# Start-up of the lagged one-hot fill on the tensor engine in the graph-attention stage

A Trainium2 kernel in raw Bass, reviewed for correctness before it was run.

## The reference

~~~python
import numpy as np
import jax
import jax.numpy as jnp
def _softmax(x, axis=-1):
    return jax.nn.softmax(x, axis=axis)
def _gelu(x):
    return jax.nn.gelu(x, approximate=True)
def _silu(x):
    return jax.nn.silu(x)
def _sigmoid(x):
    return jax.nn.sigmoid(x)
def _layernorm(x, axis=-1, eps=1e-05):
    m = jnp.mean(x, axis=axis, keepdims=True)
    v = jnp.var(x, axis=axis, keepdims=True)
    return (x - m) / jnp.sqrt(v + eps)
def _scatter_add(tgt, idx, src, axis=0):
    return tgt.at[idx].add(src)
def _segment_sum(src, seg, n):
    return jax.ops.segment_sum(src, seg, n)
kernel_name = 'mk_gnn_resnorm_d4_gnn_r16_fadf27'
def setup_inputs(seed: int=0):
    np.random.seed(seed)
    _w = jnp.asarray
    def _rec_inputs():
        import jax
        import jax.numpy as jnp
        _gk = jax.random.key(seed)
        x = -8.776e-05 + 1 * jax.random.normal(jax.random.fold_in(_gk, 1), (6250, 128), jnp.float32)
        _s = jax.random.randint(jax.random.fold_in(_gk, 2), (50000,), 0, 6250, jnp.int32)
        _d = jax.random.randint(jax.random.fold_in(_gk, 3), (50000,), 0, 6250, jnp.int32)
        _loop = jnp.arange(6250, dtype=jnp.int32)
        src = jnp.concatenate([_s, _d, _loop])
        dst = jnp.concatenate([_d, _s, _loop])
        _o = jnp.argsort(dst, stable=True)
        src = src[_o]
        dst = dst[_o]
        edge_attr_16 = 0.000254156 + 0.999948 * jax.random.normal(jax.random.fold_in(_gk, 12), (106250, 16), jnp.float32)
        edge_attr_3 = 0.000844983 + 0.999762 * jax.random.normal(jax.random.fold_in(_gk, 13), (106250, 3), jnp.float32)
        edge_weight = jax.random.uniform(jax.random.fold_in(_gk, 15), (106250,), jnp.float32, 0.0, 0.999999)
        edge_weight1 = jax.random.uniform(jax.random.fold_in(_gk, 16), (106250, 1), jnp.float32, 0.0, 5.99999)
        return (x, src, dst, edge_attr_16, edge_attr_3, edge_weight, edge_weight1)
    x, src, dst, edge_attr_16, edge_attr_3, edge_weight, edge_weight1 = _rec_inputs()
    def _L0_gnn_setup():
        import jax, jax.numpy as jnp
        import numpy as np
        import math
        N = 2500
        E = 40000
        HID = 128
        H = 8
        HD = HID // H
        CUTOFF = 5.0
        LN_EPS = 1e-05
        def _linear_params(key, out_d, in_d):
            k1, k2 = jax.random.split(key)
            s = 1.0 / np.sqrt(in_d)
            W = jax.random.uniform(k1, (out_d, in_d), minval=-s, maxval=s, dtype=jnp.float32)
            b = jax.random.uniform(k2, (out_d,), minval=-s, maxval=s, dtype=jnp.float32)
            return (W, b)
        key = jax.random.key(seed)
        ks = jax.random.split(key, 12)
        x = jax.random.normal(ks[0], (N, HID), dtype=jnp.float32)
        edge_index = jax.random.randint(ks[1], (2, E), 0, N, dtype=jnp.int64)
        edge_vec = jax.random.normal(ks[2], (E, 3), dtype=jnp.float32)
        edge_length = jax.random.uniform(ks[3], (E, 1), dtype=jnp.float32) * 6.0
        Wq, bq = _linear_params(ks[4], HID, HID)
        Wk, bk = _linear_params(ks[5], HID, HID)
        Wv, bv = _linear_params(ks[6], HID, HID)
        We1, be1 = _linear_params(ks[7], HID, 1)
        We2, be2 = _linear_params(ks[8], H, HID)
        Wo, bo = _linear_params(ks[9], HID, HID)
        ln_g = jnp.ones((HID,), jnp.float32)
        ln_b = jnp.zeros((HID,), jnp.float32)
        return {'x': x, 'edge_vec': edge_vec, 'edge_length': edge_length, 'Wq': Wq, 'bq': bq, 'Wk': Wk, 'bk': bk, 'Wv': Wv, 'bv': bv, 'We1': We1, 'be1': be1, 'We2': We2, 'be2': be2, 'Wo': Wo, 'bo': bo, 'ln_g': ln_g, 'ln_b': ln_b, 'edge_index': edge_index}
    _L0_gnn_all = _L0_gnn_setup()
    _L0_gnn_in = {k: v for k, v in _L0_gnn_all.items() if k in ('Wq', 'bq', 'Wk', 'bk', 'Wv', 'bv', 'We1', 'be1', 'We2', 'be2', 'Wo', 'bo', 'ln_g', 'ln_b')}
    del _L0_gnn_all
    def _L1_gnn_setup():
        import jax, jax.numpy as jnp
        import numpy as np
        N_NODES = 6250
        N_EDGES = 100000
        IN_DIM = 128
        HEADS = 4
        OUT_C = 32
        NEG_SLOPE = 0.2
        key = jax.random.key(seed)
        ks = jax.random.split(key, 8)
        x = jax.random.normal(ks[0], (N_NODES, IN_DIM), dtype=jnp.float32)
        s = float(np.sqrt(2.0 / (IN_DIM + HEADS * OUT_C)))
        W_l = jax.random.normal(ks[1], (IN_DIM, HEADS * OUT_C), dtype=jnp.float32) * s
        b_l = jnp.zeros((HEADS * OUT_C,), dtype=jnp.float32)
        W_r = jax.random.normal(ks[2], (IN_DIM, HEADS * OUT_C), dtype=jnp.float32) * s
        b_r = jnp.zeros((HEADS * OUT_C,), dtype=jnp.float32)
        att = jax.random.normal(ks[3], (HEADS, OUT_C), dtype=jnp.float32) * float(np.sqrt(2.0 / (HEADS + OUT_C)))
        bias = jnp.zeros((HEADS * OUT_C,), dtype=jnp.float32)
        src = jax.random.randint(ks[4], (N_EDGES,), 0, N_NODES, dtype=jnp.int64)
        dst = jax.random.randint(ks[5], (N_EDGES,), 0, N_NODES, dtype=jnp.int64)
        dst = jnp.where(dst == src, (dst + 1) % N_NODES, dst)
        return {'x': x, 'W_l': W_l, 'b_l': b_l, 'W_r': W_r, 'b_r': b_r, 'att': att, 'bias': bias, 'src': src, 'dst': dst}
    _L1_gnn_all = _L1_gnn_setup()
    _L1_gnn_in = {k: v for k, v in _L1_gnn_all.items() if k in ('W_l', 'b_l', 'W_r', 'b_r', 'att', 'bias')}
    del _L1_gnn_all
    def _L2_gnn_setup():
        import jax, jax.numpy as jnp
        import numpy as np
        N_NODES = 3125
        N_EDGES = 50000
        IN_C = 128
        OUT_C = 128
        EDGE_F = 16
        NEG_SLOPE = 0.2
        BN_EPS = 1e-05
        key = jax.random.key(seed)
        ks = jax.random.split(key, 8)
        x = jax.random.normal(ks[0], (N_NODES, IN_C), dtype=jnp.float32)
        edge_index = jax.random.randint(ks[1], (2, N_EDGES), 0, N_NODES, dtype=jnp.int64)
        edge_attr = jax.random.normal(ks[2], (N_EDGES, EDGE_F), dtype=jnp.float32)
        W = jax.random.normal(ks[3], (IN_C, OUT_C), dtype=jnp.float32) / np.sqrt(IN_C)
        att_src = jax.random.normal(ks[4], (OUT_C,), dtype=jnp.float32) / np.sqrt(OUT_C)
        att_dst = jax.random.normal(ks[5], (OUT_C,), dtype=jnp.float32) / np.sqrt(OUT_C)
        bias = jnp.zeros((OUT_C,), dtype=jnp.float32)
        gamma = jnp.ones((OUT_C,), dtype=jnp.float32)
        beta = jnp.zeros((OUT_C,), dtype=jnp.float32)
        return {'x': x, 'edge_index': edge_index, 'edge_attr': edge_attr, 'W': W, 'att_src': att_src, 'att_dst': att_dst, 'bias': bias, 'gamma': gamma, 'beta': beta}
    _L2_gnn_all = _L2_gnn_setup()
    _L2_gnn_in = {k: v for k, v in _L2_gnn_all.items() if k in ('W', 'att_src', 'att_dst', 'bias', 'gamma', 'beta')}
    del _L2_gnn_all
    def _L3_gnn_setup():
        import jax, jax.numpy as jnp
        import numpy as np
        N, E, D = (6250, 100000, 128)
        def _graph_conv(h, src, dst, Wr, br, Ws, ew=None):
            m = h[src]
            if ew is not None:
                m = m * ew[:, None]
            agg = jax.ops.segment_sum(m, dst, num_segments=h.shape[0])
            return agg @ Wr + br + h @ Ws
        key = jax.random.key(seed)
        ks = jax.random.split(key, 10)
        x = jax.random.normal(ks[0], (N, D), dtype=jnp.float32)
        edge_index = jax.random.randint(ks[1], (2, E), 0, N, dtype=jnp.int64)
        edge_weight = jax.random.uniform(ks[2], (E,), dtype=jnp.float32)
        s = 1.0 / np.sqrt(D)
        Wr0 = jax.random.uniform(ks[3], (D, D), jnp.float32, -s, s)
        br0 = jax.random.uniform(ks[4], (D,), jnp.float32, -s, s)
        Ws0 = jax.random.uniform(ks[5], (D, D), jnp.float32, -s, s)
        Wr1 = jax.random.uniform(ks[6], (D, D), jnp.float32, -s, s)
        br1 = jax.random.uniform(ks[7], (D,), jnp.float32, -s, s)
        Ws1 = jax.random.uniform(ks[8], (D, D), jnp.float32, -s, s)
        return {'x': x, 'edge_index': edge_index, 'edge_weight': edge_weight, 'Wr0': Wr0, 'br0': br0, 'Ws0': Ws0, 'Wr1': Wr1, 'br1': br1, 'Ws1': Ws1}
    _L3_gnn_all = _L3_gnn_setup()
    _L3_gnn_in = {k: v for k, v in _L3_gnn_all.items() if k in ('Wr0', 'br0', 'Ws0', 'Wr1', 'br1', 'Ws1')}
    del _L3_gnn_all
    return {'x': x, 'src': src, 'dst': dst, 'edge_attr_16': edge_attr_16, 'edge_attr_3': edge_attr_3, 'edge_weight': edge_weight, 'edge_weight1': edge_weight1, 'L0_gnn_Wq': _L0_gnn_in['Wq'], 'L0_gnn_bq': _L0_gnn_in['bq'], 'L0_gnn_Wk': _L0_gnn_in['Wk'], 'L0_gnn_bk': _L0_gnn_in['bk'], 'L0_gnn_Wv': _L0_gnn_in['Wv'], 'L0_gnn_bv': _L0_gnn_in['bv'], 'L0_gnn_We1': _L0_gnn_in['We1'], 'L0_gnn_be1': _L0_gnn_in['be1'], 'L0_gnn_We2': _L0_gnn_in['We2'], 'L0_gnn_be2': _L0_gnn_in['be2'], 'L0_gnn_Wo': _L0_gnn_in['Wo'], 'L0_gnn_bo': _L0_gnn_in['bo'], 'L0_gnn_ln_g': _L0_gnn_in['ln_g'], 'L0_gnn_ln_b': _L0_gnn_in['ln_b'], 'L1_gnn_W_l': _L1_gnn_in['W_l'], 'L1_gnn_b_l': _L1_gnn_in['b_l'], 'L1_gnn_W_r': _L1_gnn_in['W_r'], 'L1_gnn_b_r': _L1_gnn_in['b_r'], 'L1_gnn_att': _L1_gnn_in['att'], 'L1_gnn_bias': _L1_gnn_in['bias'], 'L2_gnn_W': _L2_gnn_in['W'], 'L2_gnn_att_src': _L2_gnn_in['att_src'], 'L2_gnn_att_dst': _L2_gnn_in['att_dst'], 'L2_gnn_bias': _L2_gnn_in['bias'], 'L2_gnn_gamma': _L2_gnn_in['gamma'], 'L2_gnn_beta': _L2_gnn_in['beta'], 'L3_gnn_Wr0': _L3_gnn_in['Wr0'], 'L3_gnn_br0': _L3_gnn_in['br0'], 'L3_gnn_Ws0': _L3_gnn_in['Ws0'], 'L3_gnn_Wr1': _L3_gnn_in['Wr1'], 'L3_gnn_br1': _L3_gnn_in['br1'], 'L3_gnn_Ws1': _L3_gnn_in['Ws1']}
def reference(x, src, dst, edge_attr_16, edge_attr_3, edge_weight, edge_weight1, L0_gnn_Wq, L0_gnn_bq, L0_gnn_Wk, L0_gnn_bk, L0_gnn_Wv, L0_gnn_bv, L0_gnn_We1, L0_gnn_be1, L0_gnn_We2, L0_gnn_be2, L0_gnn_Wo, L0_gnn_bo, L0_gnn_ln_g, L0_gnn_ln_b, L1_gnn_W_l, L1_gnn_b_l, L1_gnn_W_r, L1_gnn_b_r, L1_gnn_att, L1_gnn_bias, L2_gnn_W, L2_gnn_att_src, L2_gnn_att_dst, L2_gnn_bias, L2_gnn_gamma, L2_gnn_beta, L3_gnn_Wr0, L3_gnn_br0, L3_gnn_Ws0, L3_gnn_Wr1, L3_gnn_br1, L3_gnn_Ws1):
    import jax
    import jax.numpy as jnp
    def _L0_gnn_ref(x, edge_vec, edge_length, Wq, bq, Wk, bk, Wv, bv, We1, be1, We2, be2, Wo, bo, ln_g, ln_b, edge_index):
        import jax, jax.numpy as jnp
        import numpy as np
        import math
        N = 2500
        E = 40000
        HID = 128
        H = 8
        HD = HID // H
        CUTOFF = 5.0
        LN_EPS = 1e-05
        def _linear_params(key, out_d, in_d):
            k1, k2 = jax.random.split(key)
            s = 1.0 / np.sqrt(in_d)
            W = jax.random.uniform(k1, (out_d, in_d), minval=-s, maxval=s, dtype=jnp.float32)
            b = jax.random.uniform(k2, (out_d,), minval=-s, maxval=s, dtype=jnp.float32)
            return (W, b)
        row, col = (edge_index[0], edge_index[1])
        n = x.shape[0]
        q = (x @ Wq.T + bq).reshape(n, H, HD)
        k = (x @ Wk.T + bk).reshape(n, H, HD)
        v = (x @ Wv.T + bv).reshape(n, H, HD)
        attn = jnp.einsum('ehd,ehd->eh', q[row], k[col]) / math.sqrt(HD)
        edge_bias = jax.nn.silu(edge_length @ We1.T + be1) @ We2.T + be2
        attn = attn + edge_bias
        cut = 0.5 * (jnp.cos(edge_length * math.pi / CUTOFF) + 1.0)
        cut = cut * (edge_length < CUTOFF).astype(jnp.float32)
        attn = attn * cut
        attn_exp = jnp.exp(attn - jnp.max(attn, axis=0, keepdims=True))
        attn_sum = jax.ops.segment_sum(attn_exp, row, num_segments=n)
        attn = attn_exp / (attn_sum[row] + 1e-08)
        out = jax.ops.segment_sum(attn[:, :, None] * v[col], row, num_segments=n)
        out = out.reshape(n, HID) @ Wo.T + bo
        h = x + out
        mu = jnp.mean(h, axis=-1, keepdims=True)
        var = jnp.mean(jnp.square(h - mu), axis=-1, keepdims=True)
        return (h - mu) / jnp.sqrt(var + LN_EPS) * ln_g + ln_b
    def _L1_gnn_ref(x, W_l, b_l, W_r, b_r, att, bias, src, dst):
        import jax, jax.numpy as jnp
        import numpy as np
        N_NODES = 6250
        N_EDGES = 100000
        IN_DIM = 128
        HEADS = 4
        OUT_C = 32
        NEG_SLOPE = 0.2
        N = x.shape[0]
        H, C = att.shape
        x_l = (x @ W_l + b_l).reshape(N, H, C)
        x_r = (x @ W_r + b_r).reshape(N, H, C)
        loop = jnp.arange(N, dtype=src.dtype)
        s = jnp.concatenate([src, loop])
        d = jnp.concatenate([dst, loop])
        m = x_l[s] + x_r[d]
        m = jnp.where(m >= 0, m, NEG_SLOPE * m)
        e = jnp.einsum('ehc,hc->eh', m, att)
        seg_max = jax.ops.segment_max(e, d, num_segments=N)
        e = jnp.exp(e - seg_max[d])
        denom = jax.ops.segment_sum(e, d, num_segments=N)
        alpha = e / denom[d]
        out = jax.ops.segment_sum(alpha[:, :, None] * x_l[s], d, num_segments=N)
        return out.reshape(N, H * C) + bias
    def _L2_gnn_ref(x, edge_index, edge_attr, W, att_src, att_dst, bias, gamma, beta):
        import jax, jax.numpy as jnp
        import numpy as np
        N_NODES = 3125
        N_EDGES = 50000
        IN_C = 128
        OUT_C = 128
        EDGE_F = 16
        NEG_SLOPE = 0.2
        BN_EPS = 1e-05
        N = x.shape[0]
        h = x @ W
        loops = jnp.broadcast_to(jnp.arange(N, dtype=edge_index.dtype)[None, :], (2, N))
        ei = jnp.concatenate([edge_index, loops], axis=1)
        src, dst = (ei[0], ei[1])
        a_src = h @ att_src
        a_dst = h @ att_dst
        e = jax.nn.leaky_relu(a_src[src] + a_dst[dst], NEG_SLOPE)
        m = jax.ops.segment_max(e, dst, num_segments=N)
        ex = jnp.exp(e - m[dst])
        denom = jax.ops.segment_sum(ex, dst, num_segments=N)
        alpha = ex / denom[dst]
        out = jax.ops.segment_sum(alpha[:, None] * h[src], dst, num_segments=N) + bias
        mean = jnp.mean(out, axis=0)
        var = jnp.mean((out - mean) ** 2, axis=0)
        y = (out - mean) * jax.lax.rsqrt(var + BN_EPS) * gamma + beta
        return jax.nn.relu(y)
    def _L3_gnn_ref(x, edge_index, edge_weight, Wr0, br0, Ws0, Wr1, br1, Ws1):
        import jax, jax.numpy as jnp
        import numpy as np
        N, E, D = (6250, 100000, 128)
        def _graph_conv(h, src, dst, Wr, br, Ws, ew=None):
            m = h[src]
            if ew is not None:
                m = m * ew[:, None]
            agg = jax.ops.segment_sum(m, dst, num_segments=h.shape[0])
            return agg @ Wr + br + h @ Ws
        src, dst = (edge_index[0], edge_index[1])
        h = jax.nn.relu(_graph_conv(x, src, dst, Wr0, br0, Ws0, edge_weight))
        h = jax.nn.relu(_graph_conv(h, src, dst, Wr1, br1, Ws1))
        return h
    edge_index = jnp.stack([src, dst])
    x = _layernorm(x + _L0_gnn_ref(x, edge_attr_3, edge_weight1, L0_gnn_Wq, L0_gnn_bq, L0_gnn_Wk, L0_gnn_bk, L0_gnn_Wv, L0_gnn_bv, L0_gnn_We1, L0_gnn_be1, L0_gnn_We2, L0_gnn_be2, L0_gnn_Wo, L0_gnn_bo, L0_gnn_ln_g, L0_gnn_ln_b, edge_index), axis=-1)
    x = _layernorm(x + _L1_gnn_ref(x, L1_gnn_W_l, L1_gnn_b_l, L1_gnn_W_r, L1_gnn_b_r, L1_gnn_att, L1_gnn_bias, src, dst), axis=-1)
    x = _layernorm(x + _L2_gnn_ref(x, edge_index, edge_attr_16, L2_gnn_W, L2_gnn_att_src, L2_gnn_att_dst, L2_gnn_bias, L2_gnn_gamma, L2_gnn_beta), axis=-1)
    x = _layernorm(x + _L3_gnn_ref(x, edge_index, edge_weight, L3_gnn_Wr0, L3_gnn_br0, L3_gnn_Ws0, L3_gnn_Wr1, L3_gnn_br1, L3_gnn_Ws1), axis=-1)
    return x
_drawn_inputs = setup_inputs
def setup_inputs(seed=0):
    import zlib
    import numpy as np
    out = dict(_drawn_inputs(seed))
    spreads = {'L0_gnn_ln_g': (1.0, 0.2),
     'L0_gnn_ln_b': (0.0, 0.1),
     'L1_gnn_b_l': (0.0, 0.1),
     'L1_gnn_b_r': (0.0, 0.391),
     'L1_gnn_bias': (0.0, 0.1),
     'L2_gnn_bias': (0.0, 2.0),
     'L2_gnn_gamma': (1.0, 0.2),
     'L2_gnn_beta': (0.0, 0.1)}
    factors = {'edge_weight1': 200.0,
     'L0_gnn_Wq': 193.854,
     'L0_gnn_bq': 200.0,
     'L0_gnn_Wk': 200.0,
     'L0_gnn_bk': 200.0,
     'L0_gnn_We1': 200.0,
     'L0_gnn_be1': 200.0,
     'L0_gnn_We2': 200.0,
     'L0_gnn_be2': 64.0,
     'L3_gnn_br1': 7.166,
     'L0_gnn_Wv': 32.927,
     'L0_gnn_bv': 64.0,
     'L0_gnn_Wo': 26.051}
    for name, (base, spread) in spreads.items():
        noise = np.random.default_rng([zlib.crc32(name.encode()), seed]).standard_normal(out[name].shape)
        drawn = base * np.exp(spread * noise) if base else spread * noise
        out[name] = jnp.asarray(drawn.astype(out[name].dtype))
    for name, factor in factors.items():
        out[name] = (out[name] * factor).astype(out[name].dtype)
    return out
~~~

## The kernel before

This version deadlocked:

~~~text
DeadlockException: Deadlock detected!
simulate(): machine quiescent with 23 timeline(s) still parked — deadlock:
  core 0 I-15240: parked on DeviceAcquire { device: Engine { engine: PE, component: WAIT_STAGE }, role: OTHER, parts: DeviceParts { mask: 65535, mode: 0 } }
  core 0 I-15240: parked on SemWait { wait: SyncWait { sync_type: semaphore, id: 122, ant_name: Some("attend1_rel8_in0"), wait_mode: sem_ge_imm, wait_value: Some(16), wait_reg: None }, receive_overhead_ns: 29 }
  core 0 I-15241: parked on DeviceAcquire { device: Engine { engine: PE, component: WAIT_STAGE }, role: OTHER, parts: DeviceParts { mask: 65535, mode: 0 } }
  core 0 I-15244: parked on DeviceAcquire { device: Engine { engine: PE, component: WAIT_STAGE }, role: OTHER, parts: DeviceParts { mask: 65535, mode: 0 } }
  core 0 I-19866: parked on SemWait { wait: SyncWait { sync_type: semaphore, id: 134, ant_name: Some("attend1_expanded"), wait_mode: sem_ge_imm, wait_value: Some(3), wait_reg: None }, receive_overhead_ns: 8 }
  core 0 I-19868: parked on DeviceAcquire { device: Engine { engine: Activation, component: WAIT_STAGE }, role: OTHER, parts: DeviceParts { mask: 65535, mode: 0 } }
  core 0 I-19870: parked on DeviceAcquire { device: Engine { engine: Activation, component: WAIT_STAGE }, role: OTHER, parts: DeviceParts { mask: 65535, mode: 0 } }
[cut]
~~~

Parts that the change does not touch are left out, as marked.

~~~python
from contextlib import ExitStack, contextmanager
import concourse.bass as bass
from concourse import mybir
P = 128
N = 6250
E = 106250
D = 128
NB = 50
NP = NB * P
G = 7
R = 126
W = G * P
T = R * G
EP = T * P
SLOTS = 3
CB = 5
CG = 9
NCH = R // CG
CT = CG * G
RING = 19
LAG = 15
NC = NB // CB
assert EP >= E + N and NP >= N + P and R % SLOTS == 0 and R % 2 == 0 and NC * CB == NB and NC % 2 == 0
H0, H1 = 8, 4
HB = 50
BIG = 1e30
LN_EPS = 1e-5
CUTOFF = 5.0
ALU = mybir.AluOpType
ACT = mybir.ActivationFunctionType
AX = mybir.AxisListType
# ... lines 32 to 35 left out
class Stage:
    def __init__(self, nc, name, stack):
        self.nc, self.name, self.stack, self.sems = nc, name, stack, []
    def sem(self, name):
        s = self.nc.alloc_semaphore(f"{self.name}_{name}")
        self.sems.append(s)
        return s
    def sb(self, name, shape, dt=F32):
        return self.stack.enter_context(self.nc.sbuf_tensor(f"{self.name}_{name}", shape, dt))
    def ps(self, name, shape, dt=F32):
        return self.stack.enter_context(self.nc.psum_tensor(f"{self.name}_ps_{name}", shape, dt))
# ... lines 47 to 79 left out
class Order:
    def __init__(self, nc, name, keep, by_tile):
        self.name, self.by_tile = name, by_tile
        self.payload = nc.dram_tensor(f"payload_{name}", [EP, 4], F32).ap()
        self.base_dram = nc.dram_tensor(f"base_{name}", [1, R * 8], I32).ap()
        self.rel_rows = nc.dram_tensor(f"rel_rows_{name}", [R, 8, P], BF16).ap()
        sb = lambda n, s, dt=F32: keep.enter_context(nc.sbuf_tensor(f"{name}_{n}", s, dt))
# ... lines 87 to 90 left out
        if by_tile:
            self.rel_flat = nc.dram_tensor(f"rel_flat_{name}", [R, W], BF16).ap()
            self.flags = nc.dram_tensor(f"flags_{name}", [T, 4, P], F32).ap()
# ... lines 94 to 99 left out
def constants(nc, keep):
# ... lines 101 to 103 left out
    sb = lambda n, s, dt=F32: keep.enter_context(nc.sbuf_tensor(f"const_{n}", s, dt))
# ... lines 105 to 559 left out
def fold_attention(nc, raw, wide, att, att_wide, h_raw, h_wide, att_src, att_dst):
    C = D // H1
# ... lines 562 to 1009 left out
                    dve.wait_ge(fetched[s], (16 * G) * (i + 1))
                    dve.tensor_tensor(msg[:, n], rows[:, s], over_tiles(group(alpha, g), D),
                                      ALU.mult).then_inc(msg_ready, 1)
                def add(i, s):
                    g, n = deep * i + s, s % near
                    _, base = nc.values_load_multi_w_load_instructions(
                        o.base[0:1, bass.ds(g * 8, 8)], engines=[dve.engine], min_val=0, max_val=N,
                        skip_runtime_bounds_check_because="keys are node numbers")
                    dve.wait_ge(summed, g + near + 1)
                    for j in range(G):
                        at = parts[j % 2][:, bass.ds(base[j], P)]
                        dve.wait_ge(added, (g + near - 1) * G + (j + 1 if j else 2))
                        dve.tensor_tensor(at, at, ps_sum[:, n, j, :], ALU.add).then_inc(added, 1)
                for part in parts:
                    dve.memset(part[:], 0.0).then_inc(added, 1)
                dve.sem_inc(added, G * (near - 1))
                message(0, 0)
                with dve.Fori(0, R // deep - 1) as i:
                    for s in range(deep):
                        if s + 1 < deep:
                            message(i, s + 1)
                        else:
                            message(i + 1, 0)
                        add(i, s)
                for s in range(deep):
                    if s + 1 < deep:
                        message(R // deep - 1, s + 1)
                    add(R // deep - 1, s)
                dve.wait_ge(added, T + 2 + G * (near - 1))
                dve.tensor_tensor(acc[:], acc[:], odd[:], ALU.add).then_inc(joined, 1)
                dve.wait_ge(joined, 1)
            @block.tensor
            def _(pe):
                pe.sem_inc(summed, near)
                with pe.Fori(0, R // deep) as i:
                    for s in range(deep):
                        g, n = deep * i + s, s % near
                        pe.wait_ge(hot_ready, g + 1)
                        pe.wait_ge(msg_ready, g + 1)
                        pe.wait_ge(added, g * G + 2)
                        for j in range(G):
                            mm = pe.matmul(ps_sum[:, n, j, :], msg[:, n, j, :], hot[:, n, j, :], start=True, stop=True)
                        mm.then_inc(summed, 1)
def attend(nc, c, o, name, table, table_w, window, window_w, acc, heads, att):
    A, B = (2, 2) if heads == 4 else (1, 1)
    NR = B * CT
    two_sided = att is not None
    C = table_w // heads if two_sided else D // heads
    banks = [(0, 3), (3, 6), (6, G)] if two_sided else [(0, G)]
    nb = len(banks)
    last_step = R + LAG + 1
    with stage(nc, name) as st:
        rows = st.sb("rows", [P, RING, G, table_w])
        win = st.sb("win", [P, 3, G, window_w])
        rel_all, rel8 = st.sb("rel_all", [P, 2, W], BF16), st.sb("rel8", [8, 3, P], BF16)
        hot_t, hot = st.sb("hot_t", [P, 2, G, P]), st.sb("hot", [P, 2, G, P])
        mix, red = st.sb("mix", [P, G, table_w]), st.sb("red", [P, G])
        msg = st.sb("msg", [P, 2, G, D])
        sc, alpha = st.sb("sc", [P, 2, CT * heads]), st.sb("alpha", [P, 2, CT * heads])
        fl, low = st.sb("fl", [NR, 2, 4, P]), st.sb("low", [NR, 4, P])
        mf, mb, p = (st.sb(n, [NR, A, P]) for n in ("mf", "mb", "p"))
        edge, cr = st.sb("edge", [NR, 2, A]), st.sb("cr", [NR, 2, A])
        keep, chain_low, state = (st.sb(n, [A, 2, B, 64]) for n in ("keep", "chain_low", "state"))
        carry = st.sb("carry", [A, 2, NR])
        chain = st.sb("chain", [A, 2, 2, B, 64])
        run_max, run_sum, fade, total = (st.sb(n, [A, B]) for n in ("run_max", "run_sum", "fade", "total"))
        factor = st.sb("factor", [P, 1])
        ps_d, ps_sum = st.ps("d", [P, 8, P]), st.ps("sum", [P, 8, P])
        ps_x, ps_s = st.ps("x", [P, 3, 512]), st.ps("s", [P, 512])
        ps_row = ps_s[0:NR, 0:A * P]
        ps_edge = ps_s[0:A, 256:256 + 2 * NR]
        ps_cr = ps_s[0:NR, 508:508 + 2 * A]
        ps_alpha = ps_s[:, 0:A * NR]
        ps_factor = ps_s[:, 0:1]
        fetched = [st.sem(f"fetched{s}") for s in range(RING)]
        win_in, rel8_in = ([st.sem(f"{n}{s}") for s in range(3)] for n in ("win_in", "rel8_in"))
        rel_in = [st.sem(f"rel_in{s}") for s in range(2)]
        flags_in = [st.sem(f"flags_in{s}") for s in range(2)]
        (filled, squared_t, squared, hot_t_ready, hot_ready, expanded, mixed, scored, msg_ready, summed, added, cleared,
         steps) = (
            st.sem(n) for n in ("filled", "squared_t", "squared", "hot_t_ready", "hot_ready", "expanded", "mixed", "scored",
                                "msg_ready", "summed", "added", "cleared", "steps"))
        (turned, edges_out, edges_turned, carries_out, carries_turned, factor_spread, fade_ready, exp_in, exp_ready, weighed,
         alpha_turned, alpha_ready) = (
            st.sem(n) for n in ("turned", "edges_out", "edges_turned", "carries_out", "carries_turned", "factor_spread",
                                "fade_ready", "exp_in", "exp_ready", "weighed", "alpha_turned", "alpha_ready"))
        by_head = lambda t, n: t[:, n].rearrange("p (a r) -> p a r", a=A)
        of_group = lambda t, g: t[:, (g // CG) % 2].rearrange("p (h t) -> p t h", h=heads)[:, (g % CG) * G:(g % CG + 1) * G, :]
        added_before = lambda g: 1 + g * G + (g + CG - 1) // CG
        def chunk_at(g, k):
            n, left = divmod(g - k, CG)
            return n - 1 if left == 0 and 1 <= n <= NCH else None
        with nc.Block() as block:
            @block.gpsimd
            def _(pool):
                for g in range(R):
                    if g >= RING:
                        pool.wait_ge(msg_ready, g - RING + 1)
                    for j in range(G):
                        t = g * G + j
                        pool.indirect_dma_start(
                            rows[:, g % RING, j, :], None, table,
                            bass.IndirectOffsetOnAxis(ap=o.other[:, t:t + 1].bitcast(U32), axis=0)
                        ).then_inc(fetched[g % RING], 16)
            @block.sync
            def _(sp):
                for g in range(-1, last_step):
                    if g + 1 < R:
                        if g + 1 >= 2:
                            sp.wait_ge(squared_t, g)
                        sp.dma_start(rel_all[:, (g + 1) % 2, :], spread_row(o.rel_flat[g + 1], W)
                                     ).then_inc(rel_in[(g + 1) % 2], 16)
                    if 0 <= g < R:
                        _, base = nc.values_load_multi_w_load_instructions(
                            o.base[0:1, g * 8:g * 8 + 8], engines=[sp.engine], min_val=0, max_val=N,
                            skip_runtime_bounds_check_because="keys are node numbers")
                        if g >= 3:
                            sp.wait_ge(expanded, nb * (g - 2))
                        with nc.allow_non_contiguous_dma(reason="a row of one value per node"):
                            for j in range(G):
                                sp.dma_start(win[:, g % 3, j, :], window[bass.ds(base[j], P), :]).then_inc(win_in[g % 3], 16)
                    d = g - LAG + 1
                    if 0 <= d < R:
                        if d >= 3:
                            sp.wait_ge(filled, d - 2)
                        sp.dma_start(rel8[:, d % 3, :], o.rel_rows[d]).then_inc(rel8_in[d % 3], 16)
                    n = chunk_at(g + 1, 0)
                    if n is not None:
                        if n >= 2:
                            sp.wait_ge(weighed, n - 1)
                        for b in range(B):
                            sp.dma_start(fl[b * CT:(b + 1) * CT, n % 2].rearrange("r f e -> r (f e)"),
                                         o.flags[n * CT:(n + 1) * CT].rearrange("t f e -> t (f e)")
                                         ).then_inc(flags_in[n % 2], 16)
            @block.tensor
            def _(pe):
                def fill_d(g):
                    pe.wait_ge(rel8_in[g % 3], 16 * (g // 3 + 1))
                    if g:
                        pe.wait_ge(squared, g)
                    for g0, g1 in ((0, 4), (4, G)):
                        mm = pe.matmul(ps_d[:, g0:g1, :], rel8[:, g % 3, :], c.minus_pick[:, g0:g1, :],
                                       start=True, stop=True)
                    mm.then_inc(filled, 1)
                def expand(g):
                    pe.wait_ge(hot_t_ready, g + 1)
                    pe.wait_ge(win_in[g % 3], 16 * G * (g // 3 + 1))
                    if two_sided:
                        pe.wait_ge(fetched[g % RING], 16 * G * (g // RING + 1))
                    for b, (j0, j1) in enumerate(banks):
                        if two_sided and g:
                            pe.wait_ge(mixed, nb * (g - 1) + b + 1)
                        if not two_sided and g >= 2:
                            pe.wait_ge(mixed, g - 1)
                        bank = b if two_sided else g % 2
                        for j in range(j0, j1):
                            at = (j - j0) * window_w
                            mm = pe.matmul(ps_x[:, bank, at:at + window_w], hot_t[:, g % 2, j, :], win[:, g % 3, j, :],
                                           start=True, stop=not two_sided)
                            if two_sided:
                                mm = pe.matmul(ps_x[:, bank, at:at + window_w], c.ident[:], rows[:, g % RING, j, :],
                                               start=False, stop=True)
                        mm.then_inc(expanded, 1)
                def sums(g):
                    pe.wait_ge(hot_ready, g + 1)
                    pe.wait_ge(msg_ready, g + 1)
                    pe.wait_ge(added, added_before(g))
                    for j in range(G):
                        mm = pe.matmul(ps_sum[:, j, :], msg[:, g % 2, j, :], hot[:, g % 2, j, :], start=True, stop=True)
                    mm.then_inc(summed, 1)
                def turn_scores(n):
                    pe.wait_ge(scored, (n + 1) * CG)
                    pe.wait_ge(flags_in[n % 2], 16 * B * (n // 2 + 1))
                    if n:
                        pe.wait_ge(alpha_ready, n)
                    for a in range(A):
                        pe.transpose(ps_row[:, a * P:(a + 1) * P], by_head(sc, n % 2)[:, a], c.ident[:])
                    for m, at in ((0, fl[:, n % 2, 2, P - 1:P]), (1, fl[:, n % 2, 3, 0:1])):
                        mm = pe.transpose(ps_edge[:, m * NR:(m + 1) * NR], at.to_broadcast([NR, A]), c.ident[0:NR, 0:NR])
                    mm.then_inc(turned, 1)
                def turn_edges(n, phase):
                    pe.wait_ge(edges_out, 2 * n + phase + 1)
                    for m in range(2):
                        mm = pe.transpose(ps_edge[:, m * NR:(m + 1) * NR], edge[:, m, :], c.ident[0:NR, 0:NR])
                    mm.then_inc(edges_turned, 1)
                def turn_carries(n, phase):
                    pe.wait_ge(carries_out, 2 * n + phase + 1)
                    for m in range(2):
                        mm = pe.transpose(ps_cr[:, m * A:(m + 1) * A], carry[:, m, :], c.ident[0:A, 0:A])
                    mm.then_inc(carries_turned, 1)
                def spread_factor():
                    for b in range(B):
                        mm = pe.matmul(ps_factor, c.head_rows[0:A, b, :] if heads > 1 else c.ones[0:1, :],
                                       total[:, b:b + 1], start=(b == 0), stop=(b == B - 1))
                    mm.then_inc(factor_spread, 1)
                def turn_alpha(n):
                    pe.wait_ge(weighed, n + 1)
                    for a in range(A):
                        mm = pe.transpose(ps_alpha[:, a * NR:(a + 1) * NR], p[:, a, :], c.ident[0:NR, 0:NR])
                    mm.then_inc(alpha_turned, 1)
                fill_d(0)
                for g in range(last_step):
                    k0, k1, k2, k3, k4, k5 = (chunk_at(g, k) for k in range(6))
                    if g < R:
                        expand(g)
                    if k0 is not None:
                        turn_scores(k0)
                    if k1 is not None:
                        turn_edges(k1, 0)
                    if k2 is not None:
                        turn_carries(k2, 0)
                    if 0 <= g - LAG < R:
                        sums(g - LAG)
                    if 1 <= g - LAG + 1 < R:
                        fill_d(g - LAG + 1)
                    if k3 is not None:
                        turn_edges(k3, 1)
                    if k4 is not None:
                        turn_carries(k4, 1)
                        spread_factor()
                    if k5 is not None:
                        turn_alpha(k5)
            @block.scalar
            def _(act):
                def one_hot_t(g):
                    out = hot_t[:, g % 2]
                    act.wait_ge(rel_in[g % 2], 16 * (g // 2 + 1))
                    if g >= 2:
                        act.wait_ge(expanded, nb * (g - 1))
                    act.activation(out, rel_all[:, g % 2, :].rearrange("p (j e) -> p j e", e=P), ACT.Square,
                                   bias=c.minus_lane[:, 0:1]).then_inc(squared_t, 1)
                    act.wait_ge(squared_t, g + 1)
                    act.activation(out, out, ACT.Relu, bias=c.ones[:, 0:1], scale=-1.0).then_inc(hot_t_ready, 1)
                def one_hot(g):
                    out = hot[:, g % 2]
                    act.wait_ge(filled, g + 1)
                    if g >= 2:
                        act.wait_ge(summed, g - 1)
                    act.activation(out, ps_d[:, 0:G, :], ACT.Square).then_inc(squared, 1)
                    act.wait_ge(squared, g + 1)
                    act.activation(out, out, ACT.Relu, bias=c.ones[:, 0:1], scale=-1.0).then_inc(hot_ready, 1)
                def exponents(n):
                    act.wait_ge(carries_out, 2 * n + 1)
                    act.activation(fade[:], fade[:], ACT.Exp).then_inc(fade_ready, 1)
                    act.wait_ge(exp_in, n + 1)
                    if n:
                        act.wait_ge(alpha_turned, n)
                    act.activation(p[:], mb[:], ACT.Exp).then_inc(exp_ready, 1)
                def alpha_back(n):
                    act.wait_ge(alpha_turned, n + 1)
                    if n >= 2:
                        act.wait_ge(msg_ready, (n - 1) * CG)
                    act.copy(alpha[:, n % 2], ps_alpha).then_inc(alpha_ready, 1)
                one_hot_t(0)
                for g in range(last_step):
                    if chunk_at(g, 3) is not None:
                        exponents(chunk_at(g, 3))
                    if chunk_at(g, 6) is not None:
                        alpha_back(chunk_at(g, 6))
                    if g + 1 < R:
                        one_hot_t(g + 1)
                    if 0 <= g - LAG + 1 < R:
                        one_hot(g - LAG + 1)
            @block.vector
            def _(dve):
                link = Chain(dve, steps)
                def mix_in(g, b):
                    j0, j1 = banks[b]
                    dve.wait_ge(expanded, nb * g + b + 1)
                    if two_sided:
                        dve.scalar_tensor_tensor(
                            mix[:, j0:j1], ps_x[:, b, 0:(j1 - j0) * table_w].rearrange("p (j w) -> p j w", w=table_w),
                            0.0, per_tile(att, j1 - j0), ALU.max, ALU.mult).then_inc(mixed, 1)
                    else:
                        dve.wait_ge(fetched[g % RING], 16 * G * (g // RING + 1))
                        dve.tensor_tensor(red[:], ps_x[:, g % 2, 0:G], rows[:, g % RING, :, D], ALU.add).then_inc(mixed, 1)
                def score(g):
                    out = of_group(sc, g)
                    if g % CG == 0 and g >= 2 * CG:
                        dve.wait_ge(turned, g // CG - 1)
                    dve.wait_ge(mixed, nb * (g + 1))
                    if two_sided:
                        dve.tensor_reduce(out, mix[:].rearrange("p j (h c) -> p j h c", h=heads),
                                          AX.X, ALU.add).then_inc(scored, 1)
                    else:
                        dve.scalar_tensor_tensor(out[:, :, 0], red[:], 0.2, red[:], ALU.mult, ALU.max).then_inc(scored, 1)
                def message(g):
                    n = g // CG
                    dve.wait_ge(alpha_ready, n + 1)
                    dve.wait_ge(fetched[g % RING], 16 * G * (g // RING + 1))
                    if g >= 2:
                        dve.wait_ge(summed, g - 1)
                    r = rows[:, g % RING, :, 0:heads * C].rearrange("p g (h d) -> p g h d", h=heads)[:, :, :, 0:D // heads]
                    w = of_group(alpha, g).rearrange("p g (h o) -> p g h o", o=1).to_broadcast([P, G, heads, D // heads])
                    dve.tensor_tensor(msg[:, g % 2].rearrange("p g (h d) -> p g h d", h=heads), r, w,
                                      ALU.mult).then_inc(msg_ready, 1)
                def additions(g):
                    if not 0 <= g < R:
                        return
                    _, base = nc.values_load_multi_w_load_instructions(
                        o.base[0:1, g * 8:g * 8 + 8], engines=[dve.engine], min_val=0, max_val=N,
                        skip_runtime_bounds_check_because="keys are node numbers")
                    dve.wait_ge(summed, g + 1)
                    done = added_before(g)
                    if g % CG == 0:
                        dve.wait_ge(added, done)
                        at = acc[:, bass.ds(base[0], 1)]
                        dve.tensor_scalar(at, at, factor[:, 0:1], None, ALU.mult).then_inc(added, 1)
                        done += 1
                    for j in range(G):
                        dve.wait_ge(added, done + j)
                        at = acc[:, bass.ds(base[j], P)]
                        dve.tensor_tensor(at, at, ps_sum[:, j, :], ALU.add).then_inc(added, 1)
                        yield
                row_of = lambda a: ps_row[:, a * P:(a + 1) * P]
                def local_max(n):
                    f = fl[:, n % 2]
                    dve.wait_ge(turned, n + 1)
                    link(dve.tensor_scalar(low[:], f, BIG, -BIG, ALU.mult, ALU.add))
                    for m in range(2):
                        ends = ps_edge[:, m * NR:(m + 1) * NR].rearrange("a (b t) -> a b t", b=B)
                        link(dve.tensor_copy(keep[:, m, :, 1 - m:1 - m + CT], ends))
                    for a in range(A):
                        link(dve.tensor_tensor_scan(mf[:, a, :], low[:, 0, :], row_of(a), -BIG, ALU.add, ALU.max))
                        link(dve.tensor_tensor_scan(mb[:, a, ::-1], low[:, 1, ::-1], row_of(a)[:, ::-1], -BIG,
                                                    ALU.add, ALU.max))
                    link(dve.tensor_copy(edge[:, 0, :], mf[:, :, P - 1]))
                    link(dve.tensor_copy(edge[:, 1, :], mb[:, :, 0]))
                    dve.sem_inc(edges_out, 1)
                    link(dve.tensor_tensor(mf[:], mf[:], mb[:], ALU.max))
                    link(dve.tensor_scalar(chain_low[:], keep[:], BIG, -BIG, ALU.mult, ALU.add))
                def take_edges(n, phase):
                    dve.wait_ge(edges_turned, 2 * n + phase + 1)
                    for m in range(2):
                        ends = ps_edge[:, m * NR:(m + 1) * NR].rearrange("a (b t) -> a b t", b=B)
                        link(dve.tensor_copy(chain[:, phase, m, :, 1 - m:1 - m + CT], ends))
                def chain_scans(phase, how, op0, op1):
                    flat_of = lambda t: t.rearrange("a b r -> a (b r)")
                    link(dve.tensor_tensor_scan(flat_of(state[:, 0]), flat_of(how[:, 0]), flat_of(chain[:, phase, 0]), 0.0,
                                                op0, op1))
                    link(dve.tensor_tensor_scan(flat_of(state[:, 1])[:, ::-1], flat_of(how[:, 1])[:, ::-1],
                                                flat_of(chain[:, phase, 1])[:, ::-1], 0.0, op0, op1))
                    for m in range(2):
                        link(dve.tensor_copy(carry[:, m, :].rearrange("a (b t) -> a b t", b=B), state[:, m, :, m:m + CT]))
                def carry_max(n):
                    link(dve.tensor_copy(chain[:, 0, 0, :, 0], run_max[:]))
                    take_edges(n, 0)
                    chain_scans(0, chain_low, ALU.add, ALU.max)
                    link(dve.tensor_tensor(fade[:], run_max[:], state[:, 1, :, 0], ALU.subtract))
                    link(dve.tensor_scalar(fade[:], fade[:], 0.0, None, ALU.min))
                    link(dve.tensor_copy(run_max[:], state[:, 0, :, CT]))
                    dve.sem_inc(carries_out, 1)
                def whole_max(n):
                    dve.wait_ge(carries_turned, 2 * n + 1)
                    link(dve.tensor_copy(cr[:].rearrange("r m a -> r (m a)"), ps_cr))
                    for m in range(2):
                        for a in range(A):
                            link(dve.scalar_tensor_tensor(mf[:, a, :], low[:, 2 + m, :], cr[:, m, a:a + 1], mf[:, a, :],
                                                          ALU.add, ALU.max))
                    link(dve.tensor_tensor(mb[:], ps_row.rearrange("r (a e) -> r a e", a=A), mf[:], ALU.subtract))
                    dve.sem_inc(exp_in, 1)
                def local_sum(n):
                    f = fl[:, n % 2]
                    dve.wait_ge(exp_ready, n + 1)
                    for a in range(A):
                        link(dve.tensor_tensor_scan(mf[:, a, :], f[:, 0, :], p[:, a, :], 0.0, ALU.mult, ALU.add))
                        link(dve.tensor_tensor_scan(mb[:, a, ::-1], f[:, 1, ::-1], p[:, a, ::-1], 0.0, ALU.mult, ALU.add))
                    link(dve.tensor_copy(edge[:, 0, :], mf[:, :, P - 1]))
                    link(dve.tensor_copy(edge[:, 1, :], mb[:, :, 0]))
                    dve.sem_inc(edges_out, 1)
                    link(dve.tensor_tensor(mf[:], mf[:], mb[:], ALU.add))
                    link(dve.tensor_tensor(mf[:], mf[:], p[:], ALU.subtract))
                def carry_sum(n):
                    dve.wait_ge(fade_ready, n + 1)
                    link(dve.tensor_tensor(chain[:, 1, 0, :, 0], run_sum[:], fade[:], ALU.mult))
                    take_edges(n, 1)
                    chain_scans(1, keep, ALU.mult, ALU.add)
                    link(dve.tensor_tensor(total[:], chain[:, 1, 0, :, 0], state[:, 1, :, 0], ALU.add))
                    link(dve.reciprocal(total[:], total[:]))
                    link(dve.tensor_tensor(total[:], total[:], chain[:, 1, 0, :, 0], ALU.mult))
                    link(dve.tensor_copy(run_sum[:], state[:, 0, :, CT]))
                    dve.sem_inc(carries_out, 1)
                def weights(n):
                    f = fl[:, n % 2]
                    dve.wait_ge(carries_turned, 2 * n + 2)
                    dve.wait_ge(factor_spread, n + 1)
                    link(dve.tensor_copy(factor[:], ps_factor))
                    link(dve.tensor_copy(cr[:].rearrange("r m a -> r (m a)"), ps_cr))
                    for m in range(2):
                        for a in range(A):
                            link(dve.scalar_tensor_tensor(mf[:, a, :], f[:, 2 + m, :], cr[:, m, a:a + 1], mf[:, a, :],
                                                          ALU.mult, ALU.add))
                    link(dve.reciprocal(mf[:], mf[:]))
                    dve.tensor_tensor(p[:], p[:], mf[:], ALU.mult).then_inc(weighed, 1)
                for t, value in ((acc, 0.0), (run_max, -BIG), (run_sum, 0.0), (keep, 0.0)):
                    dve.memset(t[:], value).then_inc(added if t is acc else cleared, 1)
                for phase, value in ((0, -BIG), (1, 0.0)):
                    dve.memset(chain[:, phase], value).then_inc(cleared, 1)
                dve.wait_ge(cleared, 5)
                for g in range(last_step):
                    k0, k1, k2, k3, k4, k5 = (chunk_at(g, k) for k in range(6))
                    adds = additions(g - LAG - 1)
                    if 0 <= g - LAG < R:
                        message(g - LAG)
                    next(adds, None)
                    if g < R:
                        for b in range(nb):
                            next(adds, None)
                            mix_in(g, b)
                            next(adds, None)
                    for _ in adds:
                        pass
                    if k3 is not None:
                        local_sum(k3)
# ... lines 1424 to 1788 left out
def gnn_kernel(nc, out, x_in, src, dst, length, edge_weight, real, p):
    with ExitStack() as keep:
        sb = lambda n, s, dt=F32: keep.enter_context(nc.sbuf_tensor(n, s, dt))
        dram = lambda n, s: nc.dram_tensor(n, s, F32).ap()
# ... lines 1793 to 1798 left out
        with ExitStack() as first_layer:
            lsb = lambda n, s, dt=F32: first_layer.enter_context(nc.sbuf_tensor(n, s, dt))
# ... lines 1801 to 1836 left out
        LW = D + 2 * H1
        xl_table, xr_table = dram("xl_table", [NP, LW]), dram("xr_table", [NP, LW])
        column = lambda v: v.rearrange("(d o) -> d o", o=1)
        with ExitStack() as tables:
            tsb = lambda n, s: tables.enter_context(nc.sbuf_tensor(n, s, F32))
# ... lines 1842 to 1893 left out
_WEIGHTS = ["L0_gnn_Wq", "L0_gnn_bq", "L0_gnn_Wk", "L0_gnn_bk", "L0_gnn_Wv", "L0_gnn_bv", "L0_gnn_We1", "L0_gnn_be1",
# ... lines 1895 to 1898 left out
def kernel(**inputs):
# ... lines 1900 to 1921 left out
    for name, a in arrays.items():
        aps[name] = nc.dram_tensor(f"in_{name}", a.shape, mybir.dt.from_np(a.dtype), kind="ExternalInput").ap()
    out = nc.dram_tensor("out_nodes", [NP, D], F32, kind="ExternalOutput").ap()
# ... lines 1925 to 1929 left out
~~~

## The change

The attention stage pipelines 126 groups of seven edge tiles and runs the aggregation half `LAG = 15` trips behind the scoring half. The sync engine loads the small `rel8` operand on that lagged schedule. The change drops the fill of group 0 ahead of the tensor engine's loop and lets the loop issue it with the others, at trip `LAG - 1`. Every fill then runs in the trip in which its `rel8` block is loaded.

~~~diff
--- before.py
+++ after.py
@@ -1206,9 +1206,8 @@
                     pe.wait_ge(weighed, n + 1)
                     for a in range(A):
                         mm = pe.transpose(ps_alpha[:, a * NR:(a + 1) * NR], p[:, a, :], c.ident[0:NR, 0:NR])
                     mm.then_inc(alpha_turned, 1)
-                fill_d(0)
                 for g in range(last_step):
                     k0, k1, k2, k3, k4, k5 = (chunk_at(g, k) for k in range(6))
                     if g < R:
                         expand(g)
@@ -1219,9 +1218,9 @@
                     if k2 is not None:
                         turn_carries(k2, 0)
                     if 0 <= g - LAG < R:
                         sums(g - LAG)
-                    if 1 <= g - LAG + 1 < R:
+                    if 0 <= g - LAG + 1 < R:
                         fill_d(g - LAG + 1)
                     if k3 is not None:
                         turn_edges(k3, 1)
                     if k4 is not None:
~~~

## The check

The check is the build for the chip, then a run in the instruction-level simulator with its race detector on. The run must end, and the outputs must be finite and agree with the reference within bounds. The ways it can end:

A. it passes
B. a data race: two accesses to the same memory (SBUF, PSUM or DRAM) that nothing orders, a PSUM bank conflict among them
C. a semaphore race: a wait that different increments can meet, or an increment or clear that is not ordered with a wait and can change what the wait sees
D. deadlock or hang: instructions wait on each other for ever, whether the build finds the cycle, the simulator stops, or the run times out
E. NaN or inf turns up in an output or on the way
F. wrong values: finite, but they differ from the reference by more than the check allows
G. a read of memory that was never written or still holds another tile's data, or an access out of bounds
H. the build refuses the kernel: no space, an operand or instruction that the hardware rules do not allow, or a check of the builder such as low-precision accumulation
I. the chip stops the program with an error

## The review, before the run

**The old stall.** `fill_d(0)` stood before the PE loop and waited for `rel8_in[0] >= 16`. SP loads block d at trip `d = g - LAG + 1`, so block 0 comes at trip 14. From trip 3 on, SP first waits `expanded >= nb * (g - 2)`, which needs PE. ACT was parked on `expanded >= 3`, which agrees with this cycle.

**Fill after the change.** `0 <= g - LAG + 1 < R` puts `fill_d(0)` at PE trip 14 and `fill_d(125)` at trip 139, each once.
- ACT's `one_hot(g - LAG + 1)` uses the same range, so `filled >= g + 1` is met in the same trip.
- SP's slot wait `filled >= d - 2` at trip d+14 needs the fill of d-3, made at PE trip d+11.
- `squared >= g` needs `one_hot(g-1)` from ACT's previous trip.

**Cycle hunt, trip g.**
- `expand(g)` needs `hot_t_ready` from ACT trip g-1, `win_in` from SP trip g, and `mixed` from DVE trip g-1.
- The fetch for group g waits for `message(g-19)`, in DVE trip g-4.
- `sums(g-15)` needs `one_hot(g-15)` from ACT trip g-1, and `message(g-15)` and `additions(g-16)` from DVE trip g. Those additions need only PE trip g-1. The interleaved `mix_in(g, b)` needs `expand(g)`, which PE issues earlier.
- SP waits only on ACT trip g-2, PE trip g-3 and an older `weighed`.

**Chunk n, `CG = 9`.**
- PE turns the scores at 9n+9, edges at 9n+10 and carries at 9n+11.
- `exponents(n)` runs on ACT at 9n+12. It feeds `local_sum` on DVE at 9n+12, then `turn_edges(n,1)` late in PE's same trip.
- Carries and factor are turned at 9n+13, and alpha at 9n+14. `alpha_back(n)` at ACT 9n+15 just meets `message(9n)` at DVE 9n+15.
- These six phases fall on different residues mod 9. No wait points forward.

**Counts.** `added_before(g)` is one memset, 7g additions and ceil(g/9) fades, which matches the increments in `additions`. `last_step` = 142 covers `sums(125)` at trip 140 and `additions(125)` at 141. The last alpha is at trip 132. `flags_in` expects 16·B per use and gets B DMAs. `fetched` expects 112 per round and gets seven DMAs.

**SBUF reuse.**
- `rel8`, `win`, `rel_all`, `hot_t`, `hot` and `msg` are each rewritten only after the last user's semaphore.
- `rows` is freed by `msg_ready`. `expand` on the same slot is ordered through `mix_in`, which precedes `message` on DVE.
- `fl` waits `weighed >= n - 1`, covering its last reader two chunks back.
- `edge`, `carry`, `total`, `fade`, `mb` and `p` each close through a turned or ready wait.

**PSUM.** The banks are 2 (`ps_d`), 2 (`ps_sum`), 3 (`ps_x`) and 1 (`ps_s`), eight in all.
- `ps_x` is handed over per bank. In the one-sided case PE and DVE alternate banks 0 and 1.
- `ps_s` packs 256 + 252 + 4 = 512 columns and is shared by three engines, so any overlap would collide, by the Trainium skill's PSUM page. Each PE write waits for the last reader: `alpha_ready`, `edges_out`, `carries_out` or `weighed`. DVE and ACT reads wait for the PE turn.
- Only `spread_factor` and the ident matmul in `expand` accumulate. Each pair is consecutive, with `start` on its first matmul.

**Values.** The move changes no arithmetic. `fill_d(0)` writes the same `ps_d`, now nearer its reader. The -1e30 masks reach about -2e30 and stay finite.

**Least trusted.** First is `dve.sem_inc(edges_out, 1)` and its kin. They are safe only if `Chain`, not shown, waits after each linked instruction; `weights` relies on the same thing. Second, the tail of the DVE loop and the later layers are not shown, and the old run stopped before them.

Chances: A 0.74, B 0.06, C 0.03, D 0.07, E 0.02, F 0.05, G 0.01, H 0.01, I 0.01.

Forecast: A

## The result

The version failed with a data race.

~~~text
RaceCondition: Single-core race (core 0)
WRITE(attend1_mix) without proper synchronization with prior op READ(attend1_mix) which is DVE instruction #5855, but this WRITE is only synchronized with DVE instructions through #5854.
Prior Instruction I-21237 : DVE TensorReduce wait:S[attend1_mixed]>=3 out=[dt.float32@attend1_sc_set:[[504, 128], [1, 7], [63, 4]]] in=[dt.float32@attend1_mix_set:[[952, 128], [34, 28], [1, 34]]] op=AluOpType.add axis=AxisListType.X  update:S[attend1_scored]++1
Current Instruction I-21239 : DVE TensorScalarPtr wait:S[attend1_expanded]>=4 out=[dt.float32@attend1_mix_set:[[952, 128], [1, 408]]] in=[dt.float32@attend1_ps_x_set:[[1536, 128], [1, 408]], 0, dt.float32@att_wide_set:[[136, 128], [0, 3], [1, 136]]] op0=AluOpType.max reverse0=False op1=AluOpType.mult reverse1=False apply_transpose=False is_tensor_scalar_addr=False is_scalar_tensor_tensor=True is_tensor_tensor_scan=False negate_second_output=False  update:S[attend1_mixed]++1
~~~

## The repair

A later version passed the same check. Against the failing version:

~~~diff
--- before.py
+++ after.py
@@ -1268,18 +1268,20 @@
                     if g + 1 < R:
                         one_hot_t(g + 1)
                     if 0 <= g - LAG + 1 < R:
                         one_hot(g - LAG + 1)
             @block.vector
             def _(dve):
                 link = Chain(dve, steps)
                 def mix_in(g, b):
                     j0, j1 = banks[b]
+                    if g and b == 0:
+                        dve.wait_ge(scored, g)
                     dve.wait_ge(expanded, nb * g + b + 1)
                     if two_sided:
                         dve.scalar_tensor_tensor(
                             mix[:, j0:j1], ps_x[:, b, 0:(j1 - j0) * table_w].rearrange("p (j w) -> p j w", w=table_w),
                             0.0, per_tile(att, j1 - j0), ALU.max, ALU.mult).then_inc(mixed, 1)
                     else:
                         dve.wait_ge(fetched[g % RING], 16 * G * (g // RING + 1))
                         dve.tensor_tensor(red[:], ps_x[:, g % 2, 0:G], rows[:, g % RING, :, D], ALU.add).then_inc(mixed, 1)
                 def score(g):
~~~

## Why

**The fault.** `mix` is one buffer, `[P, G, table_w]`, with no second copy. `mix_in(g, b)` writes it and `score(g)` reads all of it. No wait in `mix_in` holds the next group's write until that read is done.

**Reading the message.** In this stage `banks` has three entries, so `nb = 3`, and `table_w` is 136.
- The prior instruction waits for `attend1_mixed` >= 3. `score` waits for `nb * (g + 1)`, so this is `score(0)`. It reads 28 rows of 34 floats, the whole of `mix`, and increments `scored`.
- The current instruction waits for `attend1_expanded` >= 4. `mix_in` waits for `nb * g + b + 1`, so this is `mix_in(1, 0)`. It writes 408 = 3 * 136 columns, which is bank 0.

**Why the waits do not order the two.**
- `score(0)` waits for `mixed >= 3`. That covers the three writes of group 0, which is the read-after-write side.
- `mix_in(1, 0)` waits only for `expanded >= 4`, which PE posts in `expand(1)`. For bank 0 PE first waits `mixed >= nb * (g - 1) + b + 1`, that is 1.
- `mixed` reaches 1 when `mix_in(0, 0)` ends. The chain therefore says that PSUM bank 0 of `ps_x` has been read. It says nothing about `score(0)`.
- `scored` would say it, but its only waiter in the printed code is PE: `pe.wait_ge(scored, (n + 1) * CG)`, first met at 9.

This agrees with the tool's account. The write is synchronised through DVE instruction #5854, one short of the reduce at #5855. Both instructions are on DVE, and the detector does not take program order on that engine as completion.

**Relation to the change.** The change did not create the race. It removed the stall that hid it. In the old PE order `fill_d(0)` stood before `expand(0)` and was parked on `rel8_in0`, so no group was expanded and DVE never reached `mix_in(1, 0)`. The new run got past that point and met the race in trip 1.

**The repair.** The whole difference is two lines in `mix_in`:

`if g and b == 0:`
`dve.wait_ge(scored, g)`

`score` increments `scored` once per group, so the value g means that `score(g - 1)` has completed. The wait stands before the first write of group g. The writes to banks 1 and 2 follow it in DVE's order, so one wait covers all three.

In the one-sided case `b` is always 0, so `red` gets the same protection. It has the same shape of fault: `score` reads `red[:]` and the next `mix_in` overwrites it. No run above shows that case failing.

The wait is a real ordering on the reader's completion, so it is a cure and not a silencer. It adds no deadlock, since the later version passed.

The moved `fill_d`, the lag, the `chunk_at` phases and the PSUM hand-over are not the cause of the race.

**Not settled.** The report names only the first pair. From trip 16 on, the self-waits on `added` between the interleaved additions may happen to order later pairs. That depends on where `score` is called, in lines left out, and on how the detector counts completions. A second copy of `mix` would relax the order, but the write of group g would still have to be ordered after `score(g - 2)` (not run).

## On a chip

The evidence does not settle it. The Trainium skill's VectorE page says that with no wait between two DVE instructions a same-engine read-after-write can return stale data, but this pair is a write after a read, which that page does not report measuring. If the later write did overtake the reduce, group 0's scores would be wrong with no error.

## The review in hindsight

The forecast of A was wrong. The step that failed is the list under "SBUF reuse". It opens "`rel8`, `win`, `rel_all`, `hot_t`, `hot` and `msg` are each rewritten only after the last user's semaphore" and goes on through `rows`, `fl`, `edge` and the rest. `mix` and `red` are in none of its lines, although both are single buffers, `mix` rewritten every group in the two-sided case and `red` in the one-sided case.

The review checked the PSUM side of this hand-over, rightly, and not the `mix` side: "`ps_x` is handed over per bank." That hand-over uses `mixed`, which marks the end of the write to `mix`, not of the read in `score`.

Two looks at printed code would have shown it. The declaration `mix, red = st.sb("mix", [P, G, table_w]), st.sb("red", [P, G])` has no factor of 2, unlike `hot` and `msg`. A search for waits on `scored` finds only PE's, in `turn_scores`.

The review did doubt same-engine ordering on DVE, under "Least trusted", but only for `Chain`. It did not ask which DVE instructions outside `Chain` rely on program order.

Its account of the removed stall and of the counts holds: the run went past the old stop, and the later version passed with nothing else changed in the schedule.

## What to carry to other kernels

When a change removes a deadlock, review all the code that the stalled run never reached, because faults there have not been tested. For each buffer rewritten in a loop, single-copy ones first, find the semaphore that its last reader posts and check that the next writer waits for it or for something that implies it (between compute instructions of one engine an explicit drain serves too), even when both are on one engine. A wait that proves the source has been consumed, such as the `mixed` hand-over of `ps_x`, does not prove that the destination is free.
